# A change to a kernel

A Trainium2 kernel in raw Bass. Each change is traced through the code before it is run; then its result is given, and at the end why.

## The inputs

The reference program's inputs, by name, type and shape:

~~~text
L0_attn_x: float32 [8, 256, 128]
L0_attn_Wq: float32 [128, 1024]
L0_attn_Wk: float32 [128, 1024]
L0_attn_Wv: float32 [128, 1024]
L0_attn_Wo: float32 [1024, 128]
L0_attn_W_feat: float32 [64, 128]
L0_ffn_expert_sel: float32 [32, 128]
L0_ffn_keys: float32 [32, 128, 64]
L0_ffn_values: float32 [32, 64, 128]
L1_attn_ln0_w: float32 [128]
L1_attn_ln0_b: float32 [128]
L1_attn_ln1_w: float32 [4, 128]
L1_attn_ln1_b: float32 [4, 128]
L1_attn_ln2_w: float32 [4, 128]
L1_attn_ln2_b: float32 [4, 128]
L1_attn_time_decay: float32 [4, 128]
L1_attn_time_first: float32 [4, 128]
L1_attn_tmk: float32 [4, 128]
L1_attn_tmv: float32 [4, 128]
L1_attn_tmr: float32 [4, 128]
L1_attn_Wk: float32 [4, 128, 128]
L1_attn_Wv: float32 [4, 128, 128]
L1_attn_Wr: float32 [4, 128, 128]
L1_attn_Wo: float32 [4, 128, 128]
L1_attn_cmk: float32 [4, 128]
L1_attn_cmr: float32 [4, 128]
L1_attn_Wck: float32 [4, 512, 128]
L1_attn_Wcv: float32 [4, 128, 512]
L1_attn_Wcr: float32 [4, 128, 128]
L1_ffn_gate_w: float32 [16, 128]
L1_ffn_w_gate: float32 [16, 128, 64]
L1_ffn_w_up: float32 [16, 128, 64]
L1_ffn_w_down: float32 [16, 64, 128]
L1_ffn_sw_gate: float32 [128, 64]
L1_ffn_sw_up: float32 [128, 64]
L1_ffn_sw_down: float32 [64, 128]
~~~

## The kernel

This version passes the check below. Parts that the changes do not touch are left out, as marked.

~~~python
from contextlib import ExitStack
import concourse.bass as bass
from concourse import mybir
F32 = mybir.dt.float32
BF16 = mybir.dt.bfloat16
ALU = mybir.AluOpType
ACT = mybir.ActivationFunctionType
AX = mybir.AxisListType
P = 128
B, T = 8, 256
N = B * T
G = 512
NG = N // G
NT = G // P
SEQ = G // T
H, HD, NF = 16, 64, 128
NP = H // 2
E0, K0 = 32, 4
C0 = E0 // 2
E1, K1 = 16, 8
C1 = E1 // 2 + 1
L = 4
FC = 4
T1 = T + 1
NVEC = 12
LNW, LNB, MK, MV, MR, DECAY, FIRST, LN2W, LN2B, CMK, CMR = range(11)
LN_EPS = 1e-5
DEN_EPS = 1e-6 * NF
NORM_EPS2 = 1e-24
SIG_MIN = -80.0
FAR = -1e38
TAKEN = 3e38
UNUSED = -3e38
SEMS = [
    "x_in", "wqkv_in", "wfeat_in", "wo_in", "const_in", "sel0_in", "keys_in", "vals_in", "wrwkv_in", "vec_in",
    "rgate_in", "wgu_in", "wdn_in", "shared_in", "esel_in", "sel1_in",
    "ln_centered", "ln_squared", "ln_var", "ln_logged", "ln_rstd", "ln_normed",
    "const_ready", "sel_ready", "ones_ready",
    "ng_ready", "v_done", "v_evac", "proj_done", "stack_odd", "stack_even", "odd_copied", "feat_done", "feat_exp",
    "score_done", "masked", "av_done", "den_ready", "ynormed", "yt_done", "yt_copied", "wo_done", "x1_added",
# ... lines 41 to 54 left out
def two_blocks(nc, ins, out):
    with ExitStack() as ctx:
        def sb(name, shape, dt=F32):
            return ctx.enter_context(nc.sbuf_tensor(name, shape, dt))
        S = {name: ctx.enter_context(nc.semaphore(name)) for name in SEMS}
        bank = [ctx.enter_context(nc.psum_tensor(f"bank{i}", [P, G], F32)) for i in range(8)]
        x = sb("x", [P, N])
        nrm = sb("nrm", [P, N])
        ng = sb("ng", [P, G])
# ... lines 64 to 71 left out
        keys = big[:, 0:E0 * 64]
# ... lines 73 to 76 left out
        wgu = big[:, 4096:4096 + 2 * C1 * P].rearrange("p (s e) -> p s e", s=2)
        wdn = big[:, 4096 + 2 * C1 * P:4096 + 2 * C1 * P + C1 * P].rearrange("p (c d) -> p c d", c=C1)
        sel = sb("sel", [3 * E0, C0 * P], BF16)
# ... lines 80 to 82 left out
        gt = sb("gt", [3 * E0, N], BF16)
# ... lines 84 to 112 left out
        def ones_half(n):
            return minus_half[:, 0:n]
        def dec_col(l):
            return expdec[:, l:l + 1]
        def fixed(eng):
            eng.wait_ge(S["const_in"], 16)
        def Ccol(i):
            return vec[:, L, i:i + 1]
# ... lines 121 to 123 left out
        def _(sp):
            sp.dma_start(x[:, :], dram["x"]).then_inc(S["x_in"], 16)
            sp.dma_start(consts[:, :], dram["consts"]).then_inc(S["const_in"], 16)
            sp.dma_start(wv[:, :], dram["wv"]).then_inc(S["wqkv_in"], 16)
            sp.dma_start(wq[:, :], dram["wq"]).then_inc(S["wqkv_in"], 16)
            sp.dma_start(wk[:, :], dram["wk"]).then_inc(S["wqkv_in"], 16)
            sp.dma_start(wfeat[:, :, :], dram["wfeat"]).then_inc(S["wfeat_in"], 16)
            sp.dma_start(wo[:, :, :], dram["wo"]).then_inc(S["wo_in"], 16)
            sp.dma_start(vec[:, :, :], dram["vec"]).then_inc(S["vec_in"], 16)
            sp.dma_start(esel[:, :], dram["esel"]).then_inc(S["esel_in"], 16)
            sp.dma_start(self32[:, :], dram["sel0"]).then_inc(S["sel0_in"], 16)
            sp.dma_start(keys, dram["keys"]).then_inc(S["keys_in"], 16)
            sp.dma_start(vals, dram["vals"]).then_inc(S["vals_in"], 16)
            sp.dma_start(wrwkv[:, :, :, :], dram["wrwkv"]).then_inc(S["wrwkv_in"], 16)
            sp.dma_start(rgate[:, :], dram["rgate"]).then_inc(S["rgate_in"], 16)
            sp.dma_start(wgu, dram["wgu"]).then_inc(S["wgu_in"], 16)
            sp.dma_start(wdn, dram["wdn"]).then_inc(S["wdn_in"], 16)
            sp.wait_ge(S["sel_ready"], 1)
            sp.dma_start(self32[0:3 * E1, 0:(C1 - 1) * P], dram["sel1"]).then_inc(S["sel1_in"], 16)
            with sp.Fori(0, NG) as g:
                sp.wait_ge(S["y_added"], g + 1)
                sp.dma_start(out[:, bass.ds(g * G, G)], x[:, bass.ds(g * G, G)]).then_inc(S["out_stored"], 16)
            sp.wait_ge(S["out_stored"], 16 * NG)
        rs = sb("rs", [P, N])
        h1 = stack[:, :, :, :].rearrange("p a b c -> p (a b c)")[:, 0:SEQ * T1].rearrange("p (s t) -> p s t", s=SEQ)
        h2 = stack[:, :, :, :].rearrange("p a b c -> p (a b c)")[:, 1024:1024 + SEQ * T1].rearrange("p (s t) -> p s t", s=SEQ)
        fb = feat[:, :, :, :, :].rearrange("p a b c d -> p (a b c) d")
        va = v_aug[:, :, :, :].rearrange("p a b c -> p (a b c)")
# ... lines 152 to 185 left out
        def seqs(ap):
            return ap.rearrange("p (s t) -> p s t", s=SEQ)
        def cur(buf):
            return buf.rearrange("p (s t) -> p s t", s=SEQ)[:, :, 1:T1]
        def prev(buf):
            return buf.rearrange("p (s t) -> p s t", s=SEQ)[:, :, 0:T]
        ITEMS = L * NG
        STEPS = ITEMS + 2
        @block.tensor
        def _(pe):
            def layernorm(first, src, ready):
                for g in range(NG):
                    ready(pe, g)
                    pe.matmul(bank[g][:, :], center, src[:, g * G:(g + 1) * G], start=True,
                              stop=True).then_inc(S["ln_centered"], 1)
                for g in range(NG):
                    pe.wait_ge(S["ln_squared"], first + g + 1)
                    pe.matmul(bank[4 + g][:, :], mean, lnsq[:, g, :], start=True,
                              stop=True).then_inc(S["ln_var"], 1)
            pe.wait_ge(S["const_in"], 16)
            pe.wait_ge(S["x_in"], 16)
            layernorm(0, x, lambda e, g: None)
            pe.wait_ge(S["ln_normed"], NG)
            pe.wait_ge(S["wqkv_in"], 48)
            pe.wait_ge(S["wfeat_in"], 16)
            pe.wait_ge(S["wo_in"], 16)
            PROJ, FEAT, SC, AV, YT, OUT = (0, 1), (2, 3), 4, 5, 6, 7
            with pe.Fori(0, NG) as g:
                pe.wait_ge(S["ng_ready"], g + 1)
                for u in range(2 * NT):
                    if u < 2:
                        pe.wait_ge(S["stack_odd"], 16 * g)
                        pe.wait_ge(S["stack_even"], 16 * g)
                    else:
                        pe.wait_ge(S["v_evac"], 8 * g + u - 1)
                    pe.matmul(bank[PROJ[u % 2]][:, :], ng[:, (u // 2) * P:(u // 2 + 1) * P],
                              wv[:, (u % 2) * G:(u % 2 + 1) * G], start=True, stop=True).then_inc(S["v_done"], 1)
                def proj(p, s):
                    if p == 0:
                        pe.wait_ge(S["v_evac"], 8 * g + 7 + s)
                    else:
                        pe.wait_ge(S["stack_odd"], 16 * g + 2 * (p - 1) + s + 1)
                        pe.wait_ge(S["stack_even"], 16 * g + 2 * (p - 1) + s + 1)
                    w = wq if s == 0 else wk
                    pe.matmul(bank[PROJ[s]][:, :], w[:, p * P:(p + 1) * P], ng[:, :], start=True,
                              stop=True).then_inc(S["proj_done"], 1)
                def features(p, s, h):
                    f = 4 * p + 2 * s + h
                    pe.wait_ge(S["stack_odd"], 16 * g + 2 * p + s + 1)
                    pe.wait_ge(S["stack_even"], 16 * g + 2 * p + s + 1)
                    pe.wait_ge(S["feat_exp"], 32 * g + max(f - 1, 0))
                    pe.matmul(bank[FEAT[f % 2]][:, :], wfeat[:, h, :], stack[:, s, h, :], start=True,
                              stop=True).then_inc(S["feat_done"], 1)
                def score(p, i):
                    b, h = i // 2, i % 2
                    fq, fk = feat[:, p % 2, 0, h, :], feat[:, p % 2, 1, h, :]
                    pe.wait_ge(S["feat_exp"], 32 * g + 4 * p + 4)
                    pe.wait_ge(S["masked"], 32 * g + 4 * p + i)
                    pe.matmul(bank[SC][:, 0:T], fk[:, b * T:b * T + P], fq[:, b * T:(b + 1) * T],
# ... lines 245 to 247 left out
                def attend(p, b):
                    pe.wait_ge(S["masked"], 32 * g + 4 * p + 2 * b + 2)
                    pe.wait_ge(S["ynormed"], 16 * g + 2 * p + b)
                    W = HD + 1
                    for h in range(2):
                        sc = scores[:, 2 * b + h, :]
                        o = bank[AV][:, 2 * h * W:(2 * h + 1) * W]
                        pe.matmul(o, sc[:, 0:P], v_aug[:, 2 * b, 2 * p + h, :], start=True, stop=True)
                        o = bank[AV][:, (2 * h + 1) * W:(2 * h + 2) * W]
                        pe.matmul(o, sc[:, P:2 * P], v_aug[:, 2 * b, 2 * p + h, :], start=True, stop=False)
                        mm = pe.matmul(o, sc[:, 2 * P:3 * P], v_aug[:, 2 * b + 1, 2 * p + h, :],
                                       start=False, stop=True)
                    mm.then_inc(S["av_done"], 1)
# ... lines 261 to 267 left out
                def project_out(p):
# ... lines 269 to 271 left out
                    pe.matmul(bank[OUT][:, :], wo[:, p, :], yt[:, :], start=(p == 0),
                              stop=(p == NP - 1)).then_inc(S["wo_done"], 1)
                pe.wait_ge(S["v_evac"], 8 * g + 8)
                for p in range(NP + 2):
                    a, c, d = p < NP, 1 <= p <= NP, p >= 2
# ... lines 277 to 296 left out
                        features(p, 0, 1)
                        features(p, 1, 0)
                    if c:
                        attend(p - 1, 1)
                    if a:
                        features(p, 1, 1)
            pe.wait_ge(S["x1_added"], NG)
            layernorm(NG, x, lambda e, g: None)
            pe.wait_ge(S["ln_normed"], 2 * NG)
            pe.wait_ge(S["esel_in"], 16)
            def routing(base, cols, E, w):
                with pe.Fori(0, NG) as g:
                    pe.wait_ge(S["rng_ready"], base + g + 1)
                    pe.wait_ge(S["logit_copied"], base + g)
                    if E == E1:
                        pe.wait_ge(S["sq_ready"], g + 1)
                    for t in range(NT):
                        mm = pe.matmul(bank[0][:, t * cols:t * cols + E], ng[:, t * P:(t + 1) * P], w,
                                       start=True, stop=True)
                        if E == E1:
                            mm = pe.matmul(bank[0][:, t * cols + E:t * cols + E + 1], lnsq[:, 0, t * P:(t + 1) * P],
                                           ones[:, 0:1], start=True, stop=True)
                    mm.then_inc(S["logit_done"], 1)
                    fixed(pe)
                    pe.wait_ge(S["parts_ready"], base + g + 1)
                    pe.wait_ge(S["gt_copied"], base + g)
                    for t in range(NT):
                        mm = pe.transpose(bank[1][0:3 * E, :].bitcast(BF16)[:, t * P:(t + 1) * P],
                                          parts[:, t, 0:3 * E], identb[:, :])
                    mm.then_inc(S["gt_done"], 1)
            routing(0, E0, E0, esel[:, :])
            pe.wait_ge(S["gt_copied"], NG)
            pe.wait_ge(S["keys_in"], 16)
            pe.wait_ge(S["vals_in"], 16)
            pe.wait_ge(S["sel_ready"], 1)
            with pe.Fori(0, NG) as g:
                def up(c):
                    pe.wait_ge(S["relu_done"], 16 * g + max(c - 1, 0))
                    pe.matmul(bank[2 + c % 2][:, :], keys[:, c * P:(c + 1) * P], nrm[:, bass.ds(g * G, G)],
                              start=True, stop=True).then_inc(S["up_done"], 1)
                    pe.wait_ge(S["h_done"], 16 * g + max(c - 1, 0))
                    pe.matmul(bank[4 + c % 2][:, :], sel[:, c * P:(c + 1) * P], gt[:, bass.ds(g * G, G)],
                              start=True, stop=True).then_inc(S["gbc_done"], 1)
                def down(c):
                    if c == 0:
                        pe.wait_ge(S["x2_added"], g)
                    pe.wait_ge(S["h_done"], 16 * g + c + 1)
                    pe.matmul(bank[6][:, :], vals[:, c, :], hh[:, c % 3, :], start=(c == 0),
                              stop=(c == C0 - 1)).then_inc(S["down_done"], 1)
                for c in range(C0 + 2):
                    if c < C0:
                        up(c)
                    if c >= 2:
                        down(c - 2)
            pe.wait_ge(S["x2_added"], NG)
            layernorm(2 * NG, x, lambda e, g: None)
            layernorm(3 * NG, nrm, lambda e, g: e.wait_ge(S["ln_normed"], 3 * NG if g == 0 else 3 * NG))
            pe.wait_ge(S["wrwkv_in"], 16)
            pe.wait_ge(S["ln_normed"], 4 * NG)
            CEN1, CEN2, VAR, OV, KCR, RCV = 0, 1, 2, 3, 4, 5
            def enter_a(n):
# ... lines 358 to 366 left out
            def enter_b(n):
                pe.wait_ge(S["squared1"], n + 1)
                if n >= 3:
                    pe.wait_ge(S["logged2"], n - 2)
                pe.matmul(bank[VAR][:, :], mean, sq1, start=True, stop=True).then_inc(S["var1"], 1)
# ... lines 372 to 387 left out
            def leave_o(n):
                pe.wait_ge(S["rw_done"], n + 1)
                pe.wait_ge(S["v_copied"], min(n + 2, ITEMS))
                pe.matmul(bank[OV][:, :], wrwkv[:, n // NG, 3, :], rw, start=True, stop=True).then_inc(S["o_done"], 1)
# ... lines 392 to 398 left out
            def leave_b(n):
                pe.wait_ge(S["squared2"], n + 1)
                pe.wait_ge(S["logged1"], min(n + 3, ITEMS))
                pe.matmul(bank[VAR][:, :], mean, sq2, start=True, stop=True).then_inc(S["var2"], 1)
# ... lines 403 to 435 left out
            pe.wait_ge(S["x3_added"], NG)
            layernorm(4 * NG, x, lambda e, g: None)
            pe.wait_ge(S["ln_normed"], 5 * NG)
            pe.wait_ge(S["gw_sq"], 1)
            pe.matmul(bank[7][:, 0:E1], ones, msk[:, 0, 0:E1], start=True, stop=True).then_inc(S["gw_ss"], 1)
            routing(NG, E1 + 1, E1, rgate[:, :])
            pe.wait_ge(S["gt_copied"], 2 * NG)
            pe.wait_ge(S["wgu_in"], 16)
            pe.wait_ge(S["wdn_in"], 16)
            pe.wait_ge(S["sel_ready"], 2)
            with pe.Fori(0, NG) as g:
                def up1(c):
                    m = P
                    fixed(pe)
                    pe.wait_ge(S["silu_done"], C1 * g + max(c - 1, 0))
                    pe.matmul(bank[0 + c % 2][0:m, :], wgu[:, 0, c * P:c * P + m], nrm[:, bass.ds(g * G, G)],
                              start=True, stop=True).then_inc(S["g_done"], 1)
                    fixed(pe)
                    pe.wait_ge(S["su_done"], C1 * g + max(c - 1, 0))
                    pe.matmul(bank[2 + c % 2][0:m, :], wgu[:, 1, c * P:c * P + m], nrm[:, bass.ds(g * G, G)],
                              start=True, stop=True).then_inc(S["u_done"], 1)
                    if c < C1 - 1:
                        fixed(pe)
                        pe.wait_ge(S["h1_done"], C1 * g + max(c - 1, 0))
                        pe.matmul(bank[4 + c % 2][:, :], sel[0:3 * E1, c * P:(c + 1) * P],
                                  gt[0:3 * E1, bass.ds(g * G, G)], start=True, stop=True).then_inc(S["cbc_done"], 1)
                def down1(c):
                    m = P
                    if c == 0:
                        pe.wait_ge(S["y_added"], g)
                    pe.wait_ge(S["h1_done"], C1 * g + c + 1)
                    pe.matmul(bank[6][:, :], wdn[0:m, c, :], hh[0:m, c % 3, :], start=(c == 0),
                              stop=(c == C1 - 1)).then_inc(S["down1_done"], 1)
                for c in range(C1 + 2):
                    if c < C1:
# ... lines 471 to 474 left out
        def _(act):
            nc.scalar.preload_act_table_set("natural_log_exp_and_others")
            act.wait_ge(S["vec_in"], 16)
            def layernorm(first):
                for g in range(NG):
                    act.wait_ge(S["ln_centered"], first + g + 1)
                    if first:
                        act.wait_ge(S["ln_var"], first)
                    act.activation(lnsq[:, g, :], bank[g][:, :], ACT.Square).then_inc(S["ln_squared"], 1)
                for g in range(NG):
                    act.wait_ge(S["ln_var"], first + g + 1)
                    if first:
                        act.wait_ge(S["ln_normed"], first)
                    act.activation(lnr[:, g, :], bank[4 + g][:, :], ACT.Ln, bias=Ccol(0)).then_inc(S["ln_logged"], 1)
                for g in range(NG):
                    act.wait_ge(S["ln_logged"], first + g + 1)
                    act.activation(lnr[:, g, :], lnr[:, g, :], ACT.Exp, scale=-0.5).then_inc(S["ln_rstd"], 1)
            layernorm(0)
            PROJ, FEAT = (0, 1), (2, 3)
            with act.Fori(0, NG) as g:
                def squares(p, s):
                    act.wait_ge(S["proj_done"], 16 * g + 2 * p + s + 1)
                    act.wait_ge(S["feat_done"], 32 * g + (4 * (p - 1) + 2 * s + 2 if p else 0))
                    act.activation(stack[0:64, s, 0, :], bank[PROJ[s]][0:64, :], ACT.Identity)
                    act.activation(stack[64:128, s, 0, :], bank[PROJ[s]][0:64, :],
                                   ACT.Square).then_inc(S["stack_even"], 1)
                def exps(p):
                    for f in range(4 * p, 4 * p + 4):
                        act.wait_ge(S["feat_done"], 32 * g + f + 1)
                        act.wait_ge(S["score_done"], 32 * g + (4 * (p - 1) if p >= 2 else 0))
                        act.activation(feat[:, p % 2, (f // 2) % 2, f % 2, :], bank[FEAT[f % 2]][:, :],
                                       ACT.Exp).then_inc(S["feat_exp"], 1)
                for p in range(NP):
                    squares(p, 0)
                    squares(p, 1)
                    exps(p)
            layernorm(NG)
            def routing(base, E, src):
                with act.Fori(0, NG) as g:
                    if E == E1:
                        act.wait_ge(S["rng_ready"], base + g + 1)
                        act.wait_ge(S["logit_done"], base + g)
                        act.activation(lnsq[:, 0, :], ng[:, :], ACT.Square).then_inc(S["sq_ready"], 1)
                        act.wait_ge(S["logit_scaled"], 2 * g + 2)
                    else:
                        act.wait_ge(S["logit_bounded"], base + g + 1)
                    act.wait_ge(S["gate_sum"], base + g)
                    act.activation(ex[:, :, 0:E], src[:, :, 0:E], ACT.Exp, scale=-1.0).then_inc(S["gate_exp"], 1)
            routing(0, E0, gn)
            with act.Fori(0, NG) as g:
                for c in range(C0):
                    act.wait_ge(S["up_done"], 16 * g + c + 1)
                    act.wait_ge(S["h_done"], 16 * g + max(c - 1, 0))
                    act.activation(hr[:, c % 2, :], bank[2 + c % 2][:, :], ACT.Relu).then_inc(S["relu_done"], 1)
            layernorm(2 * NG)
            layernorm(3 * NG)
# ... lines 531 to 536 left out
            def enter_sq(n):
                act.wait_ge(S["centered1"], n + 1)
                if n >= 1:
                    act.wait_ge(S["var1"], n)
                act.activation(sq1, bank[0][:, :], ACT.Square).then_inc(S["squared1"], 1)
# ... lines 542 to 591 left out
            def leave_sq(n):
                act.wait_ge(S["centered2"], n + 1)
                if n >= 1:
                    act.wait_ge(S["var2"], n)
                act.activation(sq2, bank[1][:, :], ACT.Square).then_inc(S["squared2"], 1)
# ... lines 597 to 611 left out
            def leave_relu(n):
                act.wait_ge(S["cr_done"], n + 1)
                if n >= 1:
                    act.wait_ge(S["cr_sum"], n)
                act.activation(ecr, bank[4][:, :], ACT.Identity).then_inc(S["cr_copied"], 1)
                for j in range(FC):
                    act.wait_ge(S["ck_done"], 4 * n + j + 1)
                    if n >= 1:
                        act.wait_ge(S["cv_done"], n)
                    act.activation(ckr[:, j, :], bank[6 + j % 2][:, :], ACT.Relu).then_inc(S["ck_relu"], 1)
                act.wait_ge(S["cr_bounded"], n + 1)
                act.activation(ecr, ecr, ACT.Exp, scale=-1.0).then_inc(S["cr_exp"], 1)
# ... lines 624 to 637 left out
                if a:
                    enter_evac(s)
                if c:
                    leave_relu(s - 2)
            layernorm(4 * NG)
            routing(NG, E1, lg)
            with act.Fori(0, NG) as g:
                for c in range(C1):
                    m = P
                    act.wait_ge(S["g_done"], C1 * g + c + 1)
                    act.wait_ge(S["su_done"], C1 * g + max(c - 1, 0))
                    act.activation(hr[0:m, c % 2, :], bank[0 + c % 2][0:m, :], ACT.Silu).then_inc(S["silu_done"], 1)
        @block.gpsimd
        def _(pool):
            pool.wait_ge(S["sel0_in"], 16)
            pool.tensor_copy(sel[:, :], self32[:, :]).then_inc(S["sel_ready"], 1)
            with pool.Fori(0, NG) as g:
                pool.wait_ge(S["ln_normed"], NG)
                pool.wait_ge(S["proj_done"], 16 * g)
                pool.tensor_copy(ng[:, :], nrm[:, bass.ds(g * G, G)]).then_inc(S["ng_ready"], 1)
            def routing(base):
                with pool.Fori(0, NG) as g:
                    pool.wait_ge(S["ln_normed"], 2 * NG if base == 0 else 5 * NG)
                    pool.wait_ge(S["logit_done"], base + g)
                    if base:
                        pool.wait_ge(S["sq_ready"], g)
                    pool.tensor_copy(ng[:, :], nrm[:, bass.ds(g * G, G)]).then_inc(S["rng_ready"], 1)
                    if base:
                        pool.wait_ge(S["ss_guard"], g + 1)
                        pool.wait_ge(S["logit_scaled"], 2 * g)
                        pool.tensor_tensor(gsr[:, :], gsum[:, :], ones_half(NT), ALU.pow).then_inc(S["ss_inv"], 1)
            routing(0)
            pool.wait_ge(S["x2_added"], NG)
            pool.memset(h1[:, :, 0:1], 0.0)
            pool.memset(h2[:, :, 0:1], 0.0)
            for i in range(2):
                pool.memset(kp[i].rearrange("p (s t) -> p s t", s=SEQ)[:, :, 0:1], FAR)
            pool.memset(e3b[:, :], 0.0)
            pool.memset(e4b[:, :], 0.0)
# ... lines 677 to 680 left out
            def enter(n):
                pool.wait_ge(S["affined1"], n + 1)
                if n >= 1:
                    pool.wait_ge(S["mixed1"], 3 * n)
                pool.tensor_tensor(seqs(dif1), h1[:, :, 1:T1], h1[:, :, 0:T], ALU.subtract).then_inc(S["diff1"], 1)
# ... lines 686 to 703 left out
            def leave(n):
                pool.wait_ge(S["affined2"], n + 1)
                if n >= 1:
                    pool.wait_ge(S["mixed2"], 2 * n)
                pool.tensor_tensor(seqs(dif2), h2[:, :, 1:T1], h2[:, :, 0:T], ALU.subtract).then_inc(S["diff2"], 1)
            def bound_r(n):
                pool.wait_ge(S["r_copied"], n + 1)
                pool.tensor_scalar(er[n % 2], er[n % 2], SIG_MIN, None, ALU.max).then_inc(S["r_bounded"], 1)
            def squares(n):
                pool.wait_ge(S["cr_copied"], n + 1)
                pool.tensor_scalar(ecr, ecr, SIG_MIN, None, ALU.max).then_inc(S["cr_bounded"], 1)
                for j in range(FC):
                    pool.wait_ge(S["ck_relu"], 4 * n + j + 1)
                    pool.tensor_tensor(ckr[:, j, :], ckr[:, j, :], ckr[:, j, :], ALU.mult).then_inc(S["ck_squared"], 1)
# ... lines 718 to 731 left out
            pool.wait_ge(S["x3_added"], NG)
            pool.tensor_copy(sel[0:3 * E1, 0:(C1 - 1) * P], self32[0:3 * E1, 0:(C1 - 1) * P]).then_inc(S["sel_ready"], 1)
            pool.wait_ge(S["gw_guard"], 1)
            pool.tensor_tensor(gn[:, 3, 0:E1], gn[:, 2, 0:E1], ones_half(E1), ALU.pow).then_inc(S["gw_inv"], 1)
            routing(NG)
        @block.vector
        def _(dve):
            def layernorm(first, g_src=None):
                for g in range(NG):
                    dve.wait_ge(S["ln_rstd"], first + g + 1)
                    dve.tensor_tensor(nrm[:, g * G:(g + 1) * G], bank[g][:, :], lnr[:, g, :],
                                      ALU.mult).then_inc(S["ln_normed"], 1)
# ... lines 744 to 746 left out
            dve.memset(lg[:, :, :], UNUSED)
            dve.memset(top2[:, :, :], UNUSED)
            dve.memset(v_aug[:, :, :, HD:HD + 1], 1.0).then_inc(S["const_ready"], 1)
            dve.wait_ge(S["const_ready"], 1)
            layernorm(0)
            PROJ, SC, AV, YT, OUT = (0, 1), 4, 5, 6, 7
            with dve.Fori(0, NG) as g:
                dve.wait_ge(S["av_done"], 16 * g)
                for u in range(2 * NT):
                    dve.wait_ge(S["v_done"], 8 * g + u + 1)
                    hv = H // 2
                    dve.tensor_copy(v_aug[:, u // 2, (u % 2) * hv:(u % 2 + 1) * hv, 0:HD],
                                    bank[PROJ[u % 2]][:, :].rearrange("p (h e) -> p h e", h=hv)
                                    ).then_inc(S["v_evac"], 1)
                def copies(p, s):
                    dve.wait_ge(S["proj_done"], 16 * g + 2 * p + s + 1)
                    dve.wait_ge(S["feat_done"], 32 * g + (4 * (p - 1) + 2 * s + 2 if p else 0))
                    y = stack[64:128, s, 1, :]
                    dve.tensor_copy(y, bank[PROJ[s]][64:128, :]).then_inc(S["odd_copied"], 1)
                    dve.wait_ge(S["odd_copied"], 16 * g + 2 * p + s + 1)
                    dve.tensor_tensor(stack[0:64, s, 1, :], y, y, ALU.mult).then_inc(S["stack_odd"], 1)
                def mask(p, i):
                    dve.wait_ge(S["score_done"], 32 * g + 4 * p + i + 1)
                    dve.wait_ge(S["av_done"], 16 * g + (2 * (p - 1) + i // 2 + 1 if p else 0))
                    dve.tensor_tensor(scores[:, i, :], bank[SC][:, 0:3 * P], causal, ALU.mult).then_inc(S["masked"], 1)
                def normalise(p, b):
                    n = 2 * p + b
                    av = bank[AV][:, 0:4 * (HD + 1)].rearrange("p (h j e) -> p h j e", h=2, j=2)
                    dve.wait_ge(S["av_done"], 16 * g + n + 1)
                    dve.tensor_scalar(den[:, b, :], av[:, :, :, HD], DEN_EPS, None, ALU.add).then_inc(S["den_ready"], 1)
                    dve.wait_ge(S["den_ready"], 32 * g + 2 * n + 1)
                    dve.reciprocal(rden[:, b, :], den[:, b, :]).then_inc(S["den_ready"], 1)
                    dve.wait_ge(S["den_ready"], 32 * g + 2 * n + 2)
                    dve.wait_ge(S["yt_done"], 8 * g + p)
                    for h in range(2):
                        ins_ = dve.tensor_tensor(ynorm[:, 2 * b:2 * b + 2, h, :], av[:, h, :, 0:HD],
                                                 rden[:, b, 2 * h:2 * h + 2].unsqueeze(2).to_broadcast([P, 2, HD]),
                                                 ALU.mult)
                    ins_.then_inc(S["ynormed"], 1)
                def copy_yt(p):
                    dve.wait_ge(S["yt_done"], 8 * g + p + 1)
                    dve.wait_ge(S["wo_done"], 8 * g + p)
                    dve.tensor_copy(yt[:, :], bank[YT][:, :]).then_inc(S["yt_copied"], 1)
                for p in range(NP + 2):
                    a, c, d = p < NP, 1 <= p <= NP, p >= 2
# ... lines 792 to 801 left out
                    if c:
                        mask(p - 1, 2)
                        normalise(p - 1, 0)
                        mask(p - 1, 3)
                        normalise(p - 1, 1)
                dve.wait_ge(S["wo_done"], 8 * g + 8)
                xg = x[:, bass.ds(g * G, G)]
                dve.tensor_tensor(xg, bank[OUT][:, :], xg, ALU.add).then_inc(S["x1_added"], 1)
            layernorm(NG)
            def routing(base, E, K):
                with dve.Fori(0, NG) as g:
                    n = base + g + 1
                    dve.wait_ge(S["logit_done"], n)
                    dve.wait_ge(S["gate_exp"], base + g)
                    if E == E0:
                        dve.tensor_copy(lg[:, :, 0:E], bank[0][:, 0:NT * E].rearrange("p (t e) -> p t e", t=NT)
                                        ).then_inc(S["logit_copied"], 1)
                        dve.wait_ge(S["logit_copied"], n)
                        dve.tensor_scalar(gn[:, :, 0:E], lg[:, :, 0:E], SIG_MIN, None,
                                          ALU.max).then_inc(S["logit_bounded"], 1)
                    else:
                        raw = bank[0][:, 0:NT * (E + 1)].rearrange("p (t e) -> p t e", t=NT)
                        dve.tensor_scalar(gsum[:, :], raw[:, :, E], NORM_EPS2, None, ALU.max).then_inc(S["ss_guard"], 1)
                        dve.wait_ge(S["ss_inv"], g + 1)
                        dve.tensor_tensor(lg[:, :, 0:E], raw[:, :, 0:E],
                                          gsr[:, :].unsqueeze(2).to_broadcast([P, NT, E]),
                                          ALU.mult).then_inc(S["logit_scaled"], 1)
                        dve.wait_ge(S["logit_scaled"], 2 * g + 1)
                        dve.tensor_tensor(lg[:, :, 0:E], lg[:, :, 0:E],
                                          gn[:, 3, 0:E].unsqueeze(1).to_broadcast([P, NT, E]),
                                          ALU.mult).then_inc(S["logit_scaled"], 1)
                        dve.wait_ge(S["logit_scaled"], 2 * g + 2)
                        dve.sem_inc(S["logit_copied"], 1)
                        fixed(dve)
                        dve.wait_ge(S["logit_copied"], n)
                    for t in range(NT):
                        last = dve.max(top[:, t, :], lg[:, t, 0:E])
                    last.then_inc(S["top_found"], 1)
                    if K < 8:
                        dve.wait_ge(S["top_found"], n)
                        dve.tensor_copy(top2[:, :, 0:K], top[:, :, 0:K]).then_inc(S["top_packed"], 1)
                        fixed(dve)
# ... lines 844 to 854 left out
                    dve.tensor_scalar(msk[:, :, 0:E], repl[:, :, 0:E], TAKEN, None,
                                      ALU.is_equal).then_inc(S["gate_mask"], 1)
                    dve.wait_ge(S["gate_exp"], n)
                    dve.tensor_scalar(gs[:, :, 0:E], ex[:, :, 0:E], 1.0, None, ALU.add).then_inc(S["gate_sum"], 1)
                    dve.wait_ge(S["gate_sum"], n)
                    dve.reciprocal(gr[:, :, 0:E], gs[:, :, 0:E]).then_inc(S["gate_recip"], 1)
                    dve.wait_ge(S["gate_recip"], n)
                    dve.wait_ge(S["gate_mask"], n)
                    dve.tensor_tensor(gm[:, :, 0:E], gr[:, :, 0:E], msk[:, :, 0:E], ALU.mult).then_inc(S["gate_masked"], 1)
                    dve.wait_ge(S["gate_masked"], n)
                    gates = gm
                    if E == E1:
                        dve.tensor_reduce(gsum[:, :], gm[:, :, 0:E], AX.X, ALU.add).then_inc(S["gate_norm"], 1)
                        dve.wait_ge(S["gate_norm"], 3 * g + 1)
                        dve.reciprocal(den[:, 0, :], gsum[:, :]).then_inc(S["gate_norm"], 1)
                        dve.wait_ge(S["gate_norm"], 3 * g + 2)
                        dve.tensor_tensor(gr[:, :, 0:E], gm[:, :, 0:E],
                                          den[:, 0, :].unsqueeze(2).to_broadcast([P, NT, E]),
                                          ALU.mult).then_inc(S["gate_norm"], 1)
                        dve.wait_ge(S["gate_norm"], 3 * g + 3)
                        gates = gr
                    dve.wait_ge(S["gt_done"], base + g)
                    hi, mid, lo = (parts[:, :, i * E:(i + 1) * E] for i in range(3))
                    dve.tensor_copy(hi, gates[:, :, 0:E]).then_inc(S["part_hi"], 1)
                    dve.wait_ge(S["part_hi"], n)
                    dve.tensor_tensor(r1[:, :, 0:E], gates[:, :, 0:E], hi, ALU.subtract).then_inc(S["part_r1"], 1)
                    dve.wait_ge(S["part_r1"], n)
                    dve.tensor_copy(mid, r1[:, :, 0:E]).then_inc(S["part_mid"], 1)
                    dve.wait_ge(S["part_mid"], n)
                    dve.tensor_tensor(lo, r1[:, :, 0:E], mid, ALU.subtract).then_inc(S["parts_ready"], 1)
                    dve.wait_ge(S["gt_done"], n)
                    dve.tensor_copy(gt[0:3 * E, bass.ds(g * G, G)],
                                    bank[1][0:3 * E, :].bitcast(BF16)[:, 0:G]).then_inc(S["gt_copied"], 1)
            routing(0, E0, K0)
            with dve.Fori(0, NG) as g:
                for c in range(C0):
                    dve.wait_ge(S["relu_done"], 16 * g + c + 1)
                    dve.wait_ge(S["gbc_done"], 16 * g + c + 1)
                    dve.wait_ge(S["down_done"], 16 * g + max(c - 2, 0))
                    dve.tensor_tensor(hh[:, c % 3, :], bank[4 + c % 2][:, :], hr[:, c % 2, :],
                                      ALU.mult).then_inc(S["h_done"], 1)
                dve.wait_ge(S["down_done"], 16 * g + C0)
                xg = x[:, bass.ds(g * G, G)]
                dve.tensor_tensor(xg, bank[6][:, :], xg, ALU.add).then_inc(S["x2_added"], 1)
            layernorm(2 * NG)
            for g in range(NG):
                dve.wait_ge(S["ln_rstd"], 3 * NG + g + 1)
                dve.tensor_tensor(nrm[:, g * G:(g + 1) * G], bank[g][:, :], lnr[:, g, :],
                                  ALU.mult).then_inc(S["ln_normed"], 1)
# ... lines 904 to 907 left out
            def enter_norm(n):
                dve.wait_ge(S["rstd1"], n + 1)
                if n >= 1:
                    dve.wait_ge(S["affined1"], n)
                dve.tensor_tensor(hn1, bank[0][:, :], rs1, ALU.mult).then_inc(S["normed1"], 1)
# ... lines 913 to 990 left out
            def leave_norm(n):
                dve.wait_ge(S["rstd2"], n + 1)
                if n >= 1:
                    dve.wait_ge(S["affined2"], n)
                dve.tensor_tensor(hn2, bank[1][:, :], rs2, ALU.mult).then_inc(S["normed2"], 1)
# ... lines 996 to 1035 left out
            for g in range(NG):
                dve.wait_ge(S["x_out"], ITEMS - NG + g + 1)
                xg = x[:, g * G:(g + 1) * G]
                dve.tensor_tensor(xg, xg, rs[:, g * G:(g + 1) * G], ALU.add).then_inc(S["x3_added"], 1)
            layernorm(4 * NG)
            dve.wait_ge(S["rgate_in"], 16)
            dve.tensor_tensor(msk[:, 0, 0:E1], rgate[:, :], rgate[:, :], ALU.mult).then_inc(S["gw_sq"], 1)
            dve.wait_ge(S["gw_ss"], 1)
            dve.tensor_scalar(gn[:, 2, 0:E1], bank[7][:, 0:E1], NORM_EPS2, None, ALU.max).then_inc(S["gw_guard"], 1)
            dve.wait_ge(S["gw_inv"], 1)
            routing(NG, E1, K1)
            with dve.Fori(0, NG) as g:
                for c in range(C1):
                    m = P
                    n = C1 * g + c
                    dve.wait_ge(S["silu_done"], n + 1)
                    dve.wait_ge(S["u_done"], n + 1)
                    if c < C1 - 1:
                        dve.wait_ge(S["h1_done"], C1 * g + c)
                        dve.tensor_tensor(yt[:, :], bank[2 + c % 2][:, :], hr[:, c % 2, :], ALU.mult).then_inc(S["su_done"], 1)
                        dve.wait_ge(S["su_done"], n + 1)
                        dve.wait_ge(S["cbc_done"], (C1 - 1) * g + c + 1)
                        dve.wait_ge(S["down1_done"], C1 * g + max(c - 2, 0))
                        dve.tensor_tensor(hh[:, c % 3, :], bank[4 + c % 2][:, :], yt[:, :], ALU.mult).then_inc(S["h1_done"], 1)
                    else:
                        dve.wait_ge(S["down1_done"], C1 * g + c - 2)
                        dve.tensor_tensor(hh[0:m, c % 3, :], bank[2 + c % 2][0:m, :], hr[0:m, c % 2, :],
                                          ALU.mult).then_inc(S["su_done"], 1)
                        dve.wait_ge(S["su_done"], n + 1)
                        dve.sem_inc(S["h1_done"], 1)
                dve.wait_ge(S["down1_done"], C1 * g + C1)
                xg = x[:, bass.ds(g * G, G)]
                dve.tensor_tensor(xg, bank[6][:, :], xg, ALU.add).then_inc(S["y_added"], 1)
def arrays_for(inputs):
    import numpy as np
    f = lambda a: np.ascontiguousarray(a)
    i = {k: np.asarray(v) for k, v in inputs.items()}
    c = lambda k: i["L1_attn_" + k]
    eye = np.eye(P, dtype=np.float32)
    tri = np.triu(np.ones((P, P), np.float32))
    one = np.ones((P, P), np.float32)
    consts = np.concatenate([eye - one / P, one / P, eye, one, tri, one, tri], axis=1)
    def selector(E, chunks):
        s = np.zeros((3 * E, chunks * P), np.float32)
        for part in range(3):
            for e in range(E):
                s[part * E + e, e * 64:(e + 1) * 64] = 1.0
        return s
    wf = i["L0_attn_W_feat"]
    half = np.full((HD, NF), -0.5, np.float32)
    wfeat = np.stack([np.concatenate([wf, half]), np.concatenate([half, wf])], axis=1)
    lay = []
    for l in range(L):
        ws = [c("Wk")[l].T, c("Wv")[l].T, c("Wr")[l].T, c("Wo")[l].T]
        ws += [c("Wck")[l][j * P:(j + 1) * P].T for j in range(FC)]
        ws += [c("Wcr")[l].T]
        ws += [c("Wcv")[l][:, j * P:(j + 1) * P].T for j in range(FC)]
        lay.append(np.stack(ws, axis=1))
    wrwkv = np.stack(lay, axis=1)
    vec = np.zeros((P, L + 1, NVEC), np.float32)
    for l in range(L):
        for j, k in enumerate(("ln1_w", "ln1_b", "tmk", "tmv", "tmr", "time_decay", "time_first",
                               "ln2_w", "ln2_b", "cmk", "cmr")):
            vec[:, l, j] = c(k)[l]
    vec[:, L, 0] = LN_EPS
    vec[:, L, 1] = c("ln0_w")
    vec[:, L, 2] = c("ln0_b")
    m = lambda k: i["L1_ffn_" + k]
    ed = lambda a: a.transpose(1, 0, 2).reshape(P, E1 * 64)
    pad = np.zeros((P, 64), np.float32)
    wgu = np.stack([np.concatenate([ed(m("w_gate")), m("sw_gate"), pad], axis=1),
                    np.concatenate([ed(m("w_up")), m("sw_up"), pad], axis=1)], axis=1)
    wdn = np.zeros((P, C1, P), np.float32)
    wdn[:, :C1 - 1] = m("w_down").reshape(C1 - 1, P, P).transpose(1, 0, 2)
    wdn[:64, C1 - 1] = m("sw_down")
    return {k: f(v) for k, v in {
        "x": i["L0_attn_x"].transpose(2, 0, 1).reshape(P, N),
        "consts": consts,
        "wq": i["L0_attn_Wq"], "wk": i["L0_attn_Wk"], "wv": i["L0_attn_Wv"],
        "wfeat": wfeat,
        "wo": i["L0_attn_Wo"].reshape(NP, P, P).transpose(1, 0, 2),
        "vec": vec,
        "esel": i["L0_ffn_expert_sel"].T,
        "sel0": selector(E0, C0),
        "keys": i["L0_ffn_keys"].transpose(1, 0, 2).reshape(P, E0 * 64),
        "vals": i["L0_ffn_values"].reshape(C0, P, P).transpose(1, 0, 2),
        "wrwkv": wrwkv,
        "rgate": m("gate_w").T,
        "wgu": wgu, "wdn": wdn,
        "sel1": selector(E1, C1 - 1),
    }.items()}
def kernel(**inputs):
# ... lines 1128 to 1134 left out
    for name, a in laid.items():
        arrays[f"in_{name}_dram"] = a
        args[name] = nc.dram_tensor(f"in_{name}_dram", a.shape, _mybir.dt.from_np(a.dtype), kind="ExternalInput").ap()
    out = nc.dram_tensor("out_dram", (P, N), F32, kind="ExternalOutput").ap()
# ... lines 1139 to 1143 left out
~~~

## The check

Each version is built for the chip and then run in the instruction-level simulator with its race detector on. The run must end, and the outputs must be finite and agree with the reference within bounds. A version can fail by a data race, a semaphore race, a deadlock, NaN or inf, wrong values, a read of memory that it has not written, or a refusal by the build. The simulator fills memory that was never written with NaN and refuses most reads of bytes that still belong to an earlier tile. The race detector takes semaphore waits and drains, with what follows from them, as order. Queue order serves between TensorE's matmuls and transposes, except in the row-tile case below; on another engine it does not order a compute instruction's write after an earlier compute instruction's read, whatever the distance. It also counts as data races, when nothing orders them, two engines on one PSUM bank and 32-partition quadrant, reads included; two matmuls from different row tiles of one tiling mode into one bank and quadrant; and two Pool instructions in which different Q7 cores both read or both write the same 16 partitions, the cores being counted from each operand's start partition. A wait on an engine's compute instruction covers its earlier compute instructions. Most reads of SBUF or PSUM bytes last written under another tensor's name are refused, padding included.

## Change 1, to the kernel above

~~~diff
--- before.py
+++ after.py
@@ -31,6 +31,20 @@
 FAR = -1e38
 TAKEN = 3e38
 UNUSED = -3e38
+PER_GROUP = {
+    8: ["v_done", "v_evac", "yt_done", "yt_copied", "wo_done"],
+    16: ["proj_done", "stack_odd", "stack_even", "odd_copied", "av_done", "ynormed",
+         "up_done", "gbc_done", "relu_done", "h_done", "down_done"],
+    32: ["feat_done", "feat_exp", "score_done", "masked", "den_ready"],
+    C1: ["g_done", "u_done", "silu_done", "su_done", "h1_done", "down1_done"],
+    C1 - 1: ["cbc_done"],
+    3: ["gate_norm"],
+    2: ["logit_scaled"],
+    1: ["ng_ready", "x1_added", "x2_added", "y_added", "rng_ready", "logit_done", "logit_copied", "logit_bounded",
+        "top_found", "top_packed", "top_replaced", "gate_exp", "gate_sum", "gate_recip", "gate_mask",
+        "gate_masked", "part_hi", "part_r1", "part_mid", "parts_ready", "gt_done", "gt_copied", "sq_ready",
+        "ss_guard", "ss_inv"],
+}
 SEMS = [
     "x_in", "wqkv_in", "wfeat_in", "wo_in", "const_in", "sel0_in", "keys_in", "vals_in", "wrwkv_in", "vec_in",
     "rgate_in", "wgu_in", "wdn_in", "shared_in", "esel_in", "sel1_in",
@@ -140,9 +154,9 @@
             sp.dma_start(wdn, dram["wdn"]).then_inc(S["wdn_in"], 16)
             sp.wait_ge(S["sel_ready"], 1)
             sp.dma_start(self32[0:3 * E1, 0:(C1 - 1) * P], dram["sel1"]).then_inc(S["sel1_in"], 16)
-            with sp.Fori(0, NG) as g:
+            with sp.Fori(1, NG + 1) as g:
                 sp.wait_ge(S["y_added"], g + 1)
-                sp.dma_start(out[:, bass.ds(g * G, G)], x[:, bass.ds(g * G, G)]).then_inc(S["out_stored"], 16)
+                sp.dma_start(out[:, bass.ds((g - 1) * G, G)], x[:, bass.ds((g - 1) * G, G)]).then_inc(S["out_stored"], 16)
             sp.wait_ge(S["out_stored"], 16 * NG)
         rs = sb("rs", [P, N])
         h1 = stack[:, :, :, :].rearrange("p a b c -> p (a b c)")[:, 0:SEQ * T1].rearrange("p (s t) -> p s t", s=SEQ)
@@ -210,7 +224,7 @@
             pe.wait_ge(S["wfeat_in"], 16)
             pe.wait_ge(S["wo_in"], 16)
             PROJ, FEAT, SC, AV, YT, OUT = (0, 1), (2, 3), 4, 5, 6, 7
-            with pe.Fori(0, NG) as g:
+            with pe.Fori(1, NG + 1) as g:
                 pe.wait_ge(S["ng_ready"], g + 1)
                 for u in range(2 * NT):
                     if u < 2:
@@ -300,12 +314,12 @@
                         attend(p - 1, 1)
                     if a:
                         features(p, 1, 1)
-            pe.wait_ge(S["x1_added"], NG)
+            pe.wait_ge(S["x1_added"], NG + 1)
             layernorm(NG, x, lambda e, g: None)
             pe.wait_ge(S["ln_normed"], 2 * NG)
             pe.wait_ge(S["esel_in"], 16)
             def routing(base, cols, E, w):
-                with pe.Fori(0, NG) as g:
+                with pe.Fori(1, NG + 1) as g:
                     pe.wait_ge(S["rng_ready"], base + g + 1)
                     pe.wait_ge(S["logit_copied"], base + g)
                     if E == E1:
@@ -325,17 +339,17 @@
                                           parts[:, t, 0:3 * E], identb[:, :])
                     mm.then_inc(S["gt_done"], 1)
             routing(0, E0, E0, esel[:, :])
-            pe.wait_ge(S["gt_copied"], NG)
+            pe.wait_ge(S["gt_copied"], NG + 1)
             pe.wait_ge(S["keys_in"], 16)
             pe.wait_ge(S["vals_in"], 16)
             pe.wait_ge(S["sel_ready"], 1)
-            with pe.Fori(0, NG) as g:
+            with pe.Fori(1, NG + 1) as g:
                 def up(c):
                     pe.wait_ge(S["relu_done"], 16 * g + max(c - 1, 0))
-                    pe.matmul(bank[2 + c % 2][:, :], keys[:, c * P:(c + 1) * P], nrm[:, bass.ds(g * G, G)],
+                    pe.matmul(bank[2 + c % 2][:, :], keys[:, c * P:(c + 1) * P], nrm[:, bass.ds((g - 1) * G, G)],
                               start=True, stop=True).then_inc(S["up_done"], 1)
                     pe.wait_ge(S["h_done"], 16 * g + max(c - 1, 0))
-                    pe.matmul(bank[4 + c % 2][:, :], sel[:, c * P:(c + 1) * P], gt[:, bass.ds(g * G, G)],
+                    pe.matmul(bank[4 + c % 2][:, :], sel[:, c * P:(c + 1) * P], gt[:, bass.ds((g - 1) * G, G)],
                               start=True, stop=True).then_inc(S["gbc_done"], 1)
                 def down(c):
                     if c == 0:
@@ -348,7 +362,7 @@
                         up(c)
                     if c >= 2:
                         down(c - 2)
-            pe.wait_ge(S["x2_added"], NG)
+            pe.wait_ge(S["x2_added"], NG + 1)
             layernorm(2 * NG, x, lambda e, g: None)
             layernorm(3 * NG, nrm, lambda e, g: e.wait_ge(S["ln_normed"], 3 * NG if g == 0 else 3 * NG))
             pe.wait_ge(S["wrwkv_in"], 16)
@@ -439,26 +453,26 @@
             pe.wait_ge(S["gw_sq"], 1)
             pe.matmul(bank[7][:, 0:E1], ones, msk[:, 0, 0:E1], start=True, stop=True).then_inc(S["gw_ss"], 1)
             routing(NG, E1 + 1, E1, rgate[:, :])
-            pe.wait_ge(S["gt_copied"], 2 * NG)
+            pe.wait_ge(S["gt_copied"], 2 * NG + 1)
             pe.wait_ge(S["wgu_in"], 16)
             pe.wait_ge(S["wdn_in"], 16)
             pe.wait_ge(S["sel_ready"], 2)
-            with pe.Fori(0, NG) as g:
+            with pe.Fori(1, NG + 1) as g:
                 def up1(c):
                     m = P
                     fixed(pe)
                     pe.wait_ge(S["silu_done"], C1 * g + max(c - 1, 0))
-                    pe.matmul(bank[0 + c % 2][0:m, :], wgu[:, 0, c * P:c * P + m], nrm[:, bass.ds(g * G, G)],
+                    pe.matmul(bank[0 + c % 2][0:m, :], wgu[:, 0, c * P:c * P + m], nrm[:, bass.ds((g - 1) * G, G)],
                               start=True, stop=True).then_inc(S["g_done"], 1)
                     fixed(pe)
                     pe.wait_ge(S["su_done"], C1 * g + max(c - 1, 0))
-                    pe.matmul(bank[2 + c % 2][0:m, :], wgu[:, 1, c * P:c * P + m], nrm[:, bass.ds(g * G, G)],
+                    pe.matmul(bank[2 + c % 2][0:m, :], wgu[:, 1, c * P:c * P + m], nrm[:, bass.ds((g - 1) * G, G)],
                               start=True, stop=True).then_inc(S["u_done"], 1)
                     if c < C1 - 1:
                         fixed(pe)
                         pe.wait_ge(S["h1_done"], C1 * g + max(c - 1, 0))
                         pe.matmul(bank[4 + c % 2][:, :], sel[0:3 * E1, c * P:(c + 1) * P],
-                                  gt[0:3 * E1, bass.ds(g * G, G)], start=True, stop=True).then_inc(S["cbc_done"], 1)
+                                  gt[0:3 * E1, bass.ds((g - 1) * G, G)], start=True, stop=True).then_inc(S["cbc_done"], 1)
                 def down1(c):
                     m = P
                     if c == 0:
@@ -491,7 +505,7 @@
                     act.activation(lnr[:, g, :], lnr[:, g, :], ACT.Exp, scale=-0.5).then_inc(S["ln_rstd"], 1)
             layernorm(0)
             PROJ, FEAT = (0, 1), (2, 3)
-            with act.Fori(0, NG) as g:
+            with act.Fori(1, NG + 1) as g:
                 def squares(p, s):
                     act.wait_ge(S["proj_done"], 16 * g + 2 * p + s + 1)
                     act.wait_ge(S["feat_done"], 32 * g + (4 * (p - 1) + 2 * s + 2 if p else 0))
@@ -510,7 +524,7 @@
                     exps(p)
             layernorm(NG)
             def routing(base, E, src):
-                with act.Fori(0, NG) as g:
+                with act.Fori(1, NG + 1) as g:
                     if E == E1:
                         act.wait_ge(S["rng_ready"], base + g + 1)
                         act.wait_ge(S["logit_done"], base + g)
@@ -521,7 +535,7 @@
                     act.wait_ge(S["gate_sum"], base + g)
                     act.activation(ex[:, :, 0:E], src[:, :, 0:E], ACT.Exp, scale=-1.0).then_inc(S["gate_exp"], 1)
             routing(0, E0, gn)
-            with act.Fori(0, NG) as g:
+            with act.Fori(1, NG + 1) as g:
                 for c in range(C0):
                     act.wait_ge(S["up_done"], 16 * g + c + 1)
                     act.wait_ge(S["h_done"], 16 * g + max(c - 1, 0))
@@ -641,7 +655,7 @@
                     leave_relu(s - 2)
             layernorm(4 * NG)
             routing(NG, E1, lg)
-            with act.Fori(0, NG) as g:
+            with act.Fori(1, NG + 1) as g:
                 for c in range(C1):
                     m = P
                     act.wait_ge(S["g_done"], C1 * g + c + 1)
@@ -649,25 +663,28 @@
                     act.activation(hr[0:m, c % 2, :], bank[0 + c % 2][0:m, :], ACT.Silu).then_inc(S["silu_done"], 1)
         @block.gpsimd
         def _(pool):
+            for count, names in PER_GROUP.items():
+                for name in names:
+                    pool.sem_inc(S[name], count)
             pool.wait_ge(S["sel0_in"], 16)
             pool.tensor_copy(sel[:, :], self32[:, :]).then_inc(S["sel_ready"], 1)
-            with pool.Fori(0, NG) as g:
+            with pool.Fori(1, NG + 1) as g:
                 pool.wait_ge(S["ln_normed"], NG)
                 pool.wait_ge(S["proj_done"], 16 * g)
-                pool.tensor_copy(ng[:, :], nrm[:, bass.ds(g * G, G)]).then_inc(S["ng_ready"], 1)
+                pool.tensor_copy(ng[:, :], nrm[:, bass.ds((g - 1) * G, G)]).then_inc(S["ng_ready"], 1)
             def routing(base):
-                with pool.Fori(0, NG) as g:
+                with pool.Fori(1, NG + 1) as g:
                     pool.wait_ge(S["ln_normed"], 2 * NG if base == 0 else 5 * NG)
                     pool.wait_ge(S["logit_done"], base + g)
                     if base:
                         pool.wait_ge(S["sq_ready"], g)
-                    pool.tensor_copy(ng[:, :], nrm[:, bass.ds(g * G, G)]).then_inc(S["rng_ready"], 1)
+                    pool.tensor_copy(ng[:, :], nrm[:, bass.ds((g - 1) * G, G)]).then_inc(S["rng_ready"], 1)
                     if base:
                         pool.wait_ge(S["ss_guard"], g + 1)
                         pool.wait_ge(S["logit_scaled"], 2 * g)
                         pool.tensor_tensor(gsr[:, :], gsum[:, :], ones_half(NT), ALU.pow).then_inc(S["ss_inv"], 1)
             routing(0)
-            pool.wait_ge(S["x2_added"], NG)
+            pool.wait_ge(S["x2_added"], NG + 1)
             pool.memset(h1[:, :, 0:1], 0.0)
             pool.memset(h2[:, :, 0:1], 0.0)
             for i in range(2):
@@ -750,7 +767,7 @@
             dve.wait_ge(S["const_ready"], 1)
             layernorm(0)
             PROJ, SC, AV, YT, OUT = (0, 1), 4, 5, 6, 7
-            with dve.Fori(0, NG) as g:
+            with dve.Fori(1, NG + 1) as g:
                 dve.wait_ge(S["av_done"], 16 * g)
                 for u in range(2 * NT):
                     dve.wait_ge(S["v_done"], 8 * g + u + 1)
@@ -805,11 +822,11 @@
                         mask(p - 1, 3)
                         normalise(p - 1, 1)
                 dve.wait_ge(S["wo_done"], 8 * g + 8)
-                xg = x[:, bass.ds(g * G, G)]
+                xg = x[:, bass.ds((g - 1) * G, G)]
                 dve.tensor_tensor(xg, bank[OUT][:, :], xg, ALU.add).then_inc(S["x1_added"], 1)
             layernorm(NG)
             def routing(base, E, K):
-                with dve.Fori(0, NG) as g:
+                with dve.Fori(1, NG + 1) as g:
                     n = base + g + 1
                     dve.wait_ge(S["logit_done"], n)
                     dve.wait_ge(S["gate_exp"], base + g)
@@ -883,10 +900,10 @@
                     dve.wait_ge(S["part_mid"], n)
                     dve.tensor_tensor(lo, r1[:, :, 0:E], mid, ALU.subtract).then_inc(S["parts_ready"], 1)
                     dve.wait_ge(S["gt_done"], n)
-                    dve.tensor_copy(gt[0:3 * E, bass.ds(g * G, G)],
+                    dve.tensor_copy(gt[0:3 * E, bass.ds((g - 1) * G, G)],
                                     bank[1][0:3 * E, :].bitcast(BF16)[:, 0:G]).then_inc(S["gt_copied"], 1)
             routing(0, E0, K0)
-            with dve.Fori(0, NG) as g:
+            with dve.Fori(1, NG + 1) as g:
                 for c in range(C0):
                     dve.wait_ge(S["relu_done"], 16 * g + c + 1)
                     dve.wait_ge(S["gbc_done"], 16 * g + c + 1)
@@ -894,7 +911,7 @@
                     dve.tensor_tensor(hh[:, c % 3, :], bank[4 + c % 2][:, :], hr[:, c % 2, :],
                                       ALU.mult).then_inc(S["h_done"], 1)
                 dve.wait_ge(S["down_done"], 16 * g + C0)
-                xg = x[:, bass.ds(g * G, G)]
+                xg = x[:, bass.ds((g - 1) * G, G)]
                 dve.tensor_tensor(xg, bank[6][:, :], xg, ALU.add).then_inc(S["x2_added"], 1)
             layernorm(2 * NG)
             for g in range(NG):
@@ -1044,7 +1061,7 @@
             dve.tensor_scalar(gn[:, 2, 0:E1], bank[7][:, 0:E1], NORM_EPS2, None, ALU.max).then_inc(S["gw_guard"], 1)
             dve.wait_ge(S["gw_inv"], 1)
             routing(NG, E1, K1)
-            with dve.Fori(0, NG) as g:
+            with dve.Fori(1, NG + 1) as g:
                 for c in range(C1):
                     m = P
                     n = C1 * g + c
@@ -1064,7 +1081,7 @@
                         dve.wait_ge(S["su_done"], n + 1)
                         dve.sem_inc(S["h1_done"], 1)
                 dve.wait_ge(S["down1_done"], C1 * g + C1)
-                xg = x[:, bass.ds(g * G, G)]
+                xg = x[:, bass.ds((g - 1) * G, G)]
                 dve.tensor_tensor(xg, bank[6][:, :], xg, ALU.add).then_inc(S["y_added"], 1)
 def arrays_for(inputs):
     import numpy as np
~~~

### Trace

1. The diff, hunk by hunk.
 - Constants: new dict `PER_GROUP`, from a count to a list of semaphore names.
 - SP: the store loop becomes `Fori(1, NG + 1)`; offsets into `x` and `out` become `(g - 1) * G`; `y_added` is still awaited at `g + 1`.
 - PE: five loops start at 1 (attention, routing, layer-0 experts, layer-1 experts, with routing used twice). Waits after loops rise by one: `x1_added`, `gt_copied` twice, `x2_added`. `nrm` and `gt` offsets use `g - 1`.
 - ACT: four loops start at 1; no offsets inside them.
 - Pool: a prologue of `pool.sem_inc(S[name], count)` over `PER_GROUP`; both `ng` copies read `nrm` at `g - 1`; `x2_added` at `NG + 1`.
 - DVE: four loops start at 1; `x` and `gt` offsets use `g - 1`.

2. Offsets. NG = N // G = 2048 // 512 = 4, so g runs 1, 2, 3, 4. `bass.ds((g - 1) * G, G)` starts at 0, 512, 1024 and 1536, with the last ending at 2048. These are the old slices of `x`, `nrm`, `gt` and `out`, so there is no out-of-bounds access and no new byte is touched. Every printed use of `bass.ds` in a changed loop is shifted.

3. The intended scheme. A wait at `16 * g + k` is now 16 higher than before on the same trip, so its semaphore must begin at 16. The same holds for multipliers 8, 32, C1, C1 - 1, 3, 2 and 1. The Pool prologue supplies these starts. Each semaphore used in a changed loop therefore needs its own preset.

4. Can a preset race with an ordinary increment? Pool issues every `sem_inc` before its first `ng_ready` tensor_copy. PE starts the attention loop with `pe.wait_ge(S["ng_ready"], g + 1)`, which is 2 at g = 1: one from the preset and one from the copy. PE's increments of `v_done`, `proj_done` and the rest therefore follow that wait. DVE's `dve.wait_ge(S["av_done"], 16 * g)` wants 16, which only the preset can supply before PE moves. No early race appears in the printed lines.

5. Which presets are actually made? The dict literal's keys must be worked out. `E1, K1 = 16, 8` and `C1 = E1 // 2 + 1` give C1 = 9, so the key `C1` is 9 and the key `C1 - 1` is 8. The first entry of the literal is also keyed 8: `8: ["v_done", "v_evac", "yt_done", "yt_copied", "wo_done"]`. In a Python dict literal with a repeated key, the later value replaces the earlier one.
 The dict therefore holds 8: `["cbc_done"]`, with 16, 32, 9, 3, 2 and 1 as written. The other keys are distinct. `v_done`, `v_evac`, `yt_done`, `yt_copied` and `wo_done` get no preset and begin at 0.

6. Does some other line raise those five? `v_done` is incremented by PE's value matmuls alone, and `v_evac` by DVE's copies alone, among the printed lines. Each should rise 2 * NT = 8 per group, NT being 512 // 128 = 4. No printed `sem_inc` names either outside the prologue loop, so the missing 8 is not made up.

7. First trip, g = 1, run by hand.
 - Pool: `ln_normed` reaches NG = 4 after layernorm(0), whose semaphores are not in the dict and whose waits are unchanged. `pool.wait_ge(S["proj_done"], 16 * g)` wants 16, and the preset supplies it. The copy to `ng` lifts `ng_ready` from 1 to 2.
 - PE: `ng_ready` >= 2 passes. At u = 0 and u = 1, `stack_odd` and `stack_even` are wanted at 16 and were preset to 16, so both pass. Two matmuls go to banks 0 and 1; `v_done` goes 0 to 2.
 - PE at u = 2: `pe.wait_ge(S["v_evac"], 8 * g + u - 1)` wants 8 + 2 - 1 = 9. `v_evac` is 0.
 - DVE: `av_done` >= 16 passes from the preset. At u = 0, `dve.wait_ge(S["v_done"], 8 * g + u + 1)` wants 8 + 0 + 1 = 9. `v_done` is 2.
 DVE cannot evacuate until seven more value matmuls have completed, and PE cannot issue the third until nine evacuations are counted. Neither count can change.

8. Could the wait be released by another engine? ACT's attention loop stands at `proj_done` >= 17 with 16 counted, and only PE adds to it, after the value loop. Pool's next trip waits for `proj_done` >= 32. SP, after its loads, waits for `y_added` >= 2 with 1 counted. All of them sit behind PE and DVE. There would be no middle or last trip to run on PE or DVE: they never reach g = 2 to 4.

9. The remaining places, briefly. The second routing call has base = 4: `rng_ready` is wanted at 4 + 1 + 1 = 6 on its first trip, and 1 + 4 + 1 = 6 will have been counted, which balances. `gate_norm` waits at `3 * g + 1` = 4 against a preset of 3, and `logit_scaled` at `2 * g + 1` = 3 against 2, which balance. `x1_added` at 5 and `gt_copied` at 5 and 9 balance too. `cbc_done` wants `(C1 - 1) * g + c + 1` = 9 at g = 1, c = 0, with a preset of 8, and is right. `yt_done`, `yt_copied` and `wo_done` lack 8 as well; their waits lie past the stop. The left-out parts of `project_out` and `routing` are not needed.

10. Legality. `dve.sem_inc` is already used with 1 here; counts such as 9 and 32 on `pool.sem_inc` are new, and the Trainium skill does not say that such a sequencer increment is refused. A refusal is possible but nothing shown supports it.

11. Weighing. The offsets and the shifted counts agree wherever a preset exists. The repeated key 8 strips five semaphores of theirs, and `v_done` and `v_evac` then hold PE and DVE against each other on the first attention trip, on every schedule. Nothing earlier in the run shows a race, an unwritten read or a bad value. The forecast is a deadlock, with PE at `v_evac` >= 9 and DVE at `v_done` >= 9.

Verdict before the run: it deadlocks (chance of passing: 2 in 100).

### Result

The version deadlocked.

~~~text
DeadlockException: Deadlock detected!
simulate(): machine quiescent with 10 timeline(s) still parked — deadlock:
  Core 0: PE waits for DVE, DVE waits for PE.
  The program has branches, so an instruction said to be still to come may never run.
  Core 0: PE is stuck at I-131 (Matmult, kernel.py:235): v_evac (Sem127) is 0 and must be >= 9. DVE I-4253 (TensorCopy, kernel.py:775) would add 1, but DVE is stuck at it; 7 more instructions would add to it.
  Core 0: DVE is stuck at I-4253 (TensorCopy, kernel.py:775): v_done (Sem126) is 2 and must be >= 9. PE I-122 (Matmult, kernel.py:235) adds 1 on each pass of its loop, and PE is stuck in that loop at I-131; 7 more instructions would add to it.
  Core 0: PL is stuck at I-6382 (FusedRegOps, just before kernel.py:674): proj_done (Sem128) is 16 and must be >= 32. PE I-158 (Matmult, kernel.py:244) would add 1, but comes 13 instructions after I-131, where PE is stuck; 15 more instructions would add to it.
  Core 0: SP is stuck at I-6366 (FusedRegOps, just before kernel.py:159): y_added (Sem248) is 1 and must be >= 2. DVE I-6338 (TensorTensor, kernel.py:1085) would add 1, but comes 1163 instructions after I-4253, where DVE is stuck.
  Core 0: ACT is stuck at I-1950 (RegisterAlu, just before kernel.py:512): proj_done (Sem128) is 16 and must be >= 17. PE I-158 (Matmult, kernel.py:244) would add 1, but comes 13 instructions after I-131, where PE is stuck; 15 more instructions would add to it.
~~~

## Trying a fix

Step 5 found it: the key `C1 - 1` equals 8 and replaces the first list. PE waits for `v_evac` >= 9 at 0 and DVE for `v_done` >= 9 at 2, both lacking their preset of 8. The repair has to keep all six names under one key.

~~~diff
--- before.py
+++ after.py
@@ -33,10 +33,9 @@
 UNUSED = -3e38
 PER_GROUP = {
-    8: ["v_done", "v_evac", "yt_done", "yt_copied", "wo_done"],
+    8: ["v_done", "v_evac", "yt_done", "yt_copied", "wo_done", "cbc_done"],
     16: ["proj_done", "stack_odd", "stack_even", "odd_copied", "av_done", "ynormed",
          "up_done", "gbc_done", "relu_done", "h_done", "down_done"],
     32: ["feat_done", "feat_exp", "score_done", "masked", "den_ready"],
     C1: ["g_done", "u_done", "silu_done", "su_done", "h1_done", "down1_done"],
-    C1 - 1: ["cbc_done"],
     3: ["gate_norm"],
     2: ["logit_scaled"],
~~~

With 8 preset, `v_done` reaches 9 at the first value matmul and `v_evac` reaches 9 at the first copy, so both sides move. `yt_done`, `yt_copied` and `wo_done` regain their 8, and `cbc_done` keeps it. The remaining keys 8, 16, 32, 9, 3, 2 and 1 are distinct. The risk is a wait in a left-out line, or a semaphore race with a preset, hidden until now. The printed counts balance, and the presets precede `ng_ready`, so a pass is likely. Chance of passing: 91 in 100.

The patched version passed the check.

The pass bears out that the lost presets were the fault. The messages show the stop at `v_evac` and `v_done` alone, and the run does not test the other three presets apart. The pass also shows that the printed balances and the left-out waits hold under the check. The patch cures it at build time, adds no order and keeps the whole shift; it was not run on a chip. It gives up only the computed count of `cbc_done`: the literal 8 no longer follows `C1 - 1` if E1 changes. The six names need not share one key, as was said before the run: a list of pairs of count and names, with the prologue looping over it, would keep both 8 and `C1 - 1`. No other printed place needs mending.

## Why change 1 failed

The deciding rule comes from the code: a wait shifted by one group needs its semaphore preset by one group. Python keeps the later value of a repeated key. Before the change g began at 0 and every count began at 0, so nothing had to be preset.

The presets are lost while Python builds the program, so by the code a chip would hang too (not run).

The trace in hindsight. The forecast was right. Step 5 decided it, by evaluating `C1 - 1` to 8, and step 7 followed it to the two waits that hold each other. Step 1 counts unevenly: "PE: five loops start at 1" counts routing twice, while "ACT: four loops start at 1" counts it once. PE, ACT and DVE each have four changed `Fori` lines, and routing called twice makes five loops run on each. Step 3's last sentence is too wide: `ln_normed`, `const_in` and `out_stored` are used in changed loops, but their waits do not use g and need no preset. The pass settles step 10's doubt: increments such as 9 and 32 through `pool.sem_inc` are built. It also supports step 4's finding of no early race and step 9's balances under the simulator. The missing 8 on `yt_done`, `yt_copied` and `wo_done`, named in step 9, is supplied in the patched version.

To carry over. Where a change shifts loop counters and presets semaphores from a dict with computed keys, evaluate every key and confirm that each semaphore whose wait uses the shifted counter still gets its preset.
